# A change to a kernel

A Trainium2 kernel in Tile for eight cores. Each change is traced through the code before it is run; then its result is given, and at the end why.

## The inputs

From the reference program:

~~~python
kernel_name = 'mk_perceiver_d1_seqx_r2_476550'
~~~

The reference program's inputs, by name, type and shape, before any split over the cores:

~~~text
x: bfloat16 [1, 512, 512]
ctx_1024: bfloat16 [1, 8192, 512]
L0_xattn_in_proj_weight: bfloat16 [1536, 512]
L0_xattn_in_proj_bias: bfloat16 [1536]
L0_xattn_out_proj_weight: bfloat16 [512, 512]
L0_xattn_out_proj_bias: bfloat16 [512]
L0_attn_in_proj_weight: bfloat16 [1536, 512]
L0_attn_in_proj_bias: bfloat16 [1536]
L0_attn_out_proj_weight: bfloat16 [512, 512]
L0_attn_out_proj_bias: bfloat16 [512]
L0_ffn_W_gate: bfloat16 [512, 8]
L0_ffn_W_in: bfloat16 [8, 512, 2048]
L0_ffn_b_in: bfloat16 [8, 2048]
L0_ffn_W_out: bfloat16 [8, 2048, 512]
L0_ffn_b_out: bfloat16 [8, 512]
~~~

## The kernel

This version passes the check below. Parts that the changes do not touch are left out, as marked.

~~~python
from concourse import mybir
import concourse.bass as bass
F32 = mybir.dt.float32
BF = mybir.dt.bfloat16
I32 = mybir.dt.int32
U32 = mybir.dt.uint32
AF = mybir.ActivationFunctionType
OP = mybir.AluOpType
AX = mybir.AxisListType
ET = mybir.EngineType
PSUM = bass.MemoryType.PSUM
GROUPS = [list(range(8))]
SCALE = 1.0 / float(32.0 ** 0.5)
EPS = 1e-5
BIG = 4096.0
def input_shard_spec():
    return {}
def kernel(tc, ins, outs):
    nc = tc.nc
    V, A, G, T, S = nc.vector, nc.scalar, nc.gpsimd, nc.tensor, nc.sync
    xw = ins["L0_xattn_in_proj_weight"]
    xbias = ins["L0_xattn_in_proj_bias"]
    ctx = ins["ctx_1024"][0]
    x_in = ins["x"][0]
    with (
        tc.tile_pool(name="cst", bufs=1) as cst,
        tc.tile_pool(name="wk", bufs=2) as wk,
        tc.tile_pool(name="ps", bufs=1, space=PSUM) as ps,
    ):
        def psS():
            return ps.tile([128, 3, 512], F32, tag="S", name="S", bufs=2)
        def psM():
            return ps.tile([128, 512], F32, tag="M", name="M", bufs=1)
        def psMb():
            return ps.tile([128, 8, 128], BF, tag="M", name="Mb", bufs=1)
        def psA():
            return ps.tile([128, 512], F32, tag="acc", name="acc", bufs=1)
        iotaJ = cst.tile([128, 128], F32, name="iotaJ")
        G.iota(iotaJ[:], [[1, 128]], base=0, channel_multiplier=0, allow_small_or_imprecise_dtypes=True)
        iotaP = cst.tile([128, 1], F32, name="iotaP")
        G.iota(iotaP[:], [[0, 1]], base=0, channel_multiplier=1, allow_small_or_imprecise_dtypes=True)
        mhalf = cst.tile([128, 1], F32, name="mhalf")
        G.memset(mhalf[:], -0.5)
        onesb = cst.tile([128, 128], BF, name="onesb")
        V.memset(onesb[:], 1.0)
        Vaug = cst.tile([128, 8, 16, 33], BF, name="Vaug")
        G.memset(Vaug[:, :, :, 32:33], 1.0)
        payA = cst.tile([128, 3, 528], BF, name="payA")
        pay3 = cst.tile([128, 532], BF, name="pay3")
        G.memset(pay3[:, 528:532], 0.0)
        xs = cst.tile([128, 4, 512], BF, name="xs")
        WkT = cst.tile([128, 4, 512], BF, name="WkT")
        WqT = cst.tile([128, 4, 512], BF, name="WqT")
        WvT = cst.tile([128, 4, 512], BF, name="WvT")
        cT = cst.tile([128, 4, 1024], BF, name="cT")
        bqk = cst.tile([128, 2, 4], BF, name="bqk")
        bv_bc = cst.tile([128, 512], BF, name="bv_bc")
        with tc.manual_schedule(engines={ET.SP, ET.Activation}):
            S.dma_start_transpose(WkT[:, :, 0:128], xw[512:640, :])
            A.dma_start(out=xs[:, 0], in_=x_in[0:128, :])
            S.dma_start_transpose(WqT[:, :, 0:128], xw[0:128, :])
            A.dma_start(out=xs[:, 1], in_=x_in[128:256, :])
            pid_s = S.partition_id()
            S.dma_start_transpose(cT[:, :, 0:512], ctx[bass.ds(pid_s * 1024, 512), :])
            A.dma_start(out=bqk[:], in_=xbias[0:1024].rearrange("(s c p) -> p s c", p=128, s=2), allow_slow_non_contiguous=True)
            S.dma_start_transpose(cT[:, :, 512:1024], ctx[bass.ds(pid_s * 1024 + 512, 512), :])
            A.dma_start(out=xs[:, 2:4], in_=x_in[256:512, :].rearrange("(t p) e -> p t e", p=128))
            A.dma_start(out=bv_bc[:], in_=xbias[1024:1536].unsqueeze(0).to_broadcast([128, 512]))
            dmy = cst.tile([1, 1], F32, name="dmy")
            A.activation(dmy[:], onesb[0:1, 0:1], AF.Exp)
            S.dma_start_transpose(WvT[:], xw[1024:1536, :])
            S.dma_start_transpose(WkT[:, :, 128:512], xw[640:1024, :])
            S.dma_start_transpose(WqT[:, :, 128:512], xw[128:512, :])
            Wo2Tr = cst.tile([128, 4, 64], BF, name="Wo2Tr")
            S.dma_start_transpose(Wo2Tr[:], ins["L0_attn_out_proj_weight"][bass.ds(pid_s * 64, 64), :])
            xT = wk.tile([128, 4, 512], BF, name="xT", tag="bigB", bufs=1)
            S.dma_start_transpose(xT[:], x_in[:, :])
            WoT = cst.tile([128, 4, 512], BF, name="WoT")
            S.dma_start_transpose(WoT[:], ins["L0_xattn_out_proj_weight"][:, :])
            xs48 = cst.tile([48, 512], BF, name="xs48")
            for t in range(3):
                S.dma_start(out=xs48[16 * t:16 * t + 16, :], in_=x_in[bass.ds(pid_s * 16 + 128 * t, 16), :])
            Wv2 = cst.tile([128, 4, 512], BF, name="Wv2")
            aw = ins["L0_attn_in_proj_weight"].rearrange("(c j t d) e -> t j d c e", t=3, d=32, j=4)[2]
            ab = ins["L0_attn_in_proj_bias"].rearrange("(c j t d) -> t j d c", t=3, d=32, j=4)[2]
            bv2 = cst.tile([128, 4], BF, name="bv2")
            for j in range(4):
                S.dma_start(out=Wv2[32 * j:32 * j + 32, :], in_=aw[j])
            bo_col = cst.tile([128, 4], BF, name="bo_col")
            S.dma_start(out=bo_col[:], in_=ins["L0_xattn_out_proj_bias"].rearrange("(c p) -> p c", p=128), allow_slow_non_contiguous=True)
            Won = wk.tile([128, 4, 512], BF, name="Won", tag="bigA", bufs=1)
# ... lines 92 to 94 left out
            Wo2n = wk.tile([128, 4, 512], BF, name="Wo2n", bufs=1)
            S.dma_start(out=Wo2n[:], in_=ins["L0_attn_out_proj_weight"].rearrange("(c p) v -> p c v", p=128))
            bo2_col = cst.tile([128, 4], BF, name="bo2_col")
            S.dma_start(out=bo2_col[:], in_=ins["L0_attn_out_proj_bias"].rearrange("(c p) -> p c", p=128), allow_slow_non_contiguous=True)
            bo2r = cst.tile([1, 64], BF, name="bo2r")
            S.dma_start(out=bo2r[:], in_=ins["L0_attn_out_proj_bias"][bass.ds(pid_s * 64, 64)].unsqueeze(0))
            bo_row = cst.tile([1, 512], BF, name="bo_row")
            S.dma_start(out=bo_row[:], in_=ins["L0_xattn_out_proj_bias"][:].unsqueeze(0))
            Wg = cst.tile([128, 4, 8], BF, name="Wg")
            S.dma_start(out=Wg[:], in_=ins["L0_ffn_W_gate"].rearrange("(c p) e -> p c e", p=128))
            rowb = cst.tile([1, 512], BF, name="rowb")
            S.dma_start(out=rowb[:], in_=ins["L0_ffn_b_out"][bass.ds(pid_s, 1), :])
            b_in = cst.tile([1, 2048], BF, name="b_in")
            S.dma_start(out=b_in[:], in_=ins["L0_ffn_b_in"][bass.ds(pid_s, 1), :])
            Win = cst.tile([128, 4, 2048], BF, name="Win")
            S.dma_start(out=Win[:], in_=ins["L0_ffn_W_in"][bass.ds(pid_s, 1)].rearrange("o (c p) m -> p (o c) m", p=128))
            Wout = cst.tile([128, 16, 512], BF, name="Wout")
            S.dma_start(out=Wout[:], in_=ins["L0_ffn_W_out"][bass.ds(pid_s, 1)].rearrange("o (m p) d -> p (o m) d", p=128))
        pid_v = V.partition_id()
        def rsqrt(var, n):
            v = wk.tile([128, n], F32, name="rs_v", tag=f"rs_v{n}")
            V.tensor_scalar(v[:], var, EPS, None, OP.add)
            yi = wk.tile([128, n], I32, name="rs_i", tag=f"rs_i{n}")
            V.tensor_scalar(yi[:], v[:].bitcast(I32), -0.5, float(0x5F3759DF), OP.mult, OP.add)
            y = yi[:].bitcast(F32)
            for _ in range(2):
                t = wk.tile([128, n], F32, name="rs_t", tag=f"rs_t{n}")
                if n == 1:
                    V.scalar_tensor_tensor(t[:], y, v[:], y, OP.mult, OP.mult)
                else:
                    V.tensor_tensor(t[:], y, y, OP.mult)
                    V.tensor_tensor(t[:], t[:], v[:], OP.mult)
                V.tensor_scalar(t[:], t[:], -0.5, 1.5, OP.mult, OP.add)
                y2 = wk.tile([128, n], F32, name="rs_y", tag=f"rs_y{n}", bufs=3)
                V.tensor_tensor(y2[:], y, t[:], OP.mult)
                y = y2[:]
            return y
        def layernorm(dst, src, pool=False):
            st = wk.tile([128, 6], F32, name="bn_s", bufs=4)
            V.bn_stats(st[:], src)
            mv = wk.tile([128, 2], F32, name="bn_m", bufs=4)
            V.bn_aggr(mv[:], st[:])
            if pool:
                ve = wk.tile([128, 1], F32, name="bn_e", bufs=4)
                V.tensor_scalar(ve[:], mv[:, 1:2], EPS, None, OP.add)
                rt = wk.tile([128, 1], F32, name="bn_r", bufs=4)
                G.tensor_tensor(rt[:], ve[:], mhalf[:], OP.pow)
# ... lines 142 to 145 left out
        def transpose4(src, name, eng=None):
            pt = psMb()
            for c in range(4):
                T.transpose(pt[:, c], src[:, c * 128:(c + 1) * 128], ident[:])
            dst = wk.tile([128, 4, 128], BF, name=name)
            V.tensor_copy(dst[:], pt[:, 0:4])
            return dst
        xnT = cst.tile([128, 4, 512], BF, name="xnT")
        KT = cst.tile([128, 4, 1024], BF, name="KT")
        QT = cst.tile([128, 4, 512], BF, name="QT")
        xn = {}
        def ln_x(t):
            xn[t] = wk.tile([128, 512], BF, name="xn", bufs=4)
            layernorm(xn[t][:], xs[:, t], pool=True)
        def tr_x(t):
            pt = psMb()
            for c in range(4):
                T.transpose(pt[:, c], xn[t][:, c * 128:(c + 1) * 128], ident[:])
            V.tensor_copy(xnT[:, :, t * 128:(t + 1) * 128], pt[:, 0:4])
        def k_proj(g, n):
            m = psM()
            for c in range(4):
                T.matmul(m[:], lhsT=WkT[:, c, g * 128:(g + 1) * 128], rhs=cT[:, c, n * 512:(n + 1) * 512], start=(c == 0), stop=(c == 3))
                if c < 3:
                    yield
            V.tensor_scalar(KT[:, g, n * 512:(n + 1) * 512], m[:], bqf[:, 1, g:g + 1], None, OP.add)
        def q_proj(g, q0, q1):
            m = psM()
            n = (q1 - q0) * 128
            for c in range(4):
                T.matmul(m[:, 0:n], lhsT=WqT[:, c, g * 128:(g + 1) * 128], rhs=xnT[:, c, q0 * 128:q1 * 128], start=(c == 0), stop=(c == 3))
                if c < 3:
                    yield
            V.tensor_scalar(QT[:, g, q0 * 128:q1 * 128], m[:, 0:n], bqf[:, 0, g:g + 1], None, OP.add)
        last_pro = [None]
        def after(ins, prev, why):
            tc.add_manual_dep(ins.ins, prev.ins.name, mybir.DependencyInfo(mybir.DependencyClass.NoSync, mybir.DependencyReason.DATA), reason=why)
        def v_proj(g, n):
            m = psM()
            for k in range(4):
                kt = n * 4 + k
                for c in range(4):
                    mm = T.matmul(m[:, k * 128:(k + 1) * 128], lhsT=cT[:, c, kt * 128:(kt + 1) * 128], rhs=WvT[:, c, g * 128:(g + 1) * 128], start=(c == 0), stop=(c == 3))
                if k < 3:
                    yield
            V.tensor_tensor(Vaug[:, n * 4:n * 4 + 4, 4 * g:4 * g + 4, 0:32], m[:].rearrange("p (k h d) -> p k h d", d=32, h=4),
                            bv_bc[:, g * 128:(g + 1) * 128].rearrange("p (h d) -> p h d", d=32).unsqueeze(1).to_broadcast([128, 4, 4, 32]), OP.add)
        NA = 3
        banksA = [(g, kt, j) for g in range(4) for kt in range(8) for j in range(4)]
        banksB = [(g, hf, j) for g in range(4) for hf in range(2) for j in range(4)]
        units = [(0, banksA[i:i + 3]) for i in range(0, 128, 3)] + [(1, banksB[i:i + 3]) for i in range(0, 32, 3)]
        nA = 43
        accs = [None]
        def emit_qk(u):
            s = psS()
            ph, bk = units[u]
            n = len(bk)
            p = wk.tile([128, 3, 512], BF, name="P", bufs=4)
            if ph == 0:
                for b, (g, kt, j) in enumerate(bk):
                    T.matmul(s[:, b, 0:384], lhsT=KT[32 * j:32 * j + 32, g, kt * 128:(kt + 1) * 128], rhs=QT[32 * j:32 * j + 32, g, 0:384], start=True, stop=True)
                A.activation(p[:, 0:n, 0:384], s[:, 0:n, 0:384], AF.Exp, scale=SCALE)
            else:
                for kt in range(4):
                    for b, (g, hf, j) in enumerate(bk):
                        k0 = (hf * 4 + kt) * 128
                        T.matmul(s[:, b, kt * 128:(kt + 1) * 128], lhsT=KT[32 * j:32 * j + 32, g, k0:k0 + 128],
                                 rhs=QT[32 * j:32 * j + 32, g, 384:512], start=True, stop=True)
                A.activation(p[:, 0:n], s[:, 0:n], AF.Exp, scale=SCALE)
            return p
        def emit_av(p, b, ph, bank):
            g, k, j = bank
            if k == 0 and j == 0:
                accs[0] = psA()
            ac = accs[0]
            if ph == 0:
                for qb in range(3):
                    T.matmul(ac[:, (qb * 4 + j) * 33:(qb * 4 + j + 1) * 33], lhsT=p[:, b, qb * 128:(qb + 1) * 128], rhs=Vaug[:, k, 4 * g + j, :],
                             start=(k == 0 and j == 0 and qb == 0), stop=(k == 7 and j == 3 and qb == 2), skip_group_check=True)
                if k == 7 and j == 3:
                    av = ac[:, 0:396].rearrange("p (q h d) -> p q h d", d=33, h=4)
                    V.tensor_copy(payA[:, :, g * 128:(g + 1) * 128].rearrange("p q (h d) -> p q h d", d=32), av[:, :, :, 0:32])
                    V.tensor_copy(payA[:, :, 512 + 4 * g:516 + 4 * g], av[:, :, :, 32])
                    if g == 3:
                        reduce_own()
                    return True
                return False
            for kt in range(4):
                T.matmul(ac[:, j * 33:(j + 1) * 33], lhsT=p[:, b, kt * 128:(kt + 1) * 128], rhs=Vaug[:, k * 4 + kt, 4 * g + j, :],
                         start=(k == 0 and j == 0 and kt == 0), stop=(k == 1 and j == 3 and kt == 3), skip_group_check=True)
            if k == 1 and j == 3:
                av = ac[:, 0:132].rearrange("p (h d) -> p h d", d=33)
                ev = (lambda o, i: A.copy(o, i)) if g == 3 else (lambda o, i: V.tensor_copy(o, i))
                ev(pay3[:, g * 128:(g + 1) * 128].rearrange("p (h d) -> p h d", d=32), av[:, :, 0:32])
                ev(pay3[:, 512 + 4 * g:516 + 4 * g], av[:, :, 32])
                return True
            return False
        parts = {}
        def exchange(out, src, **pat):
            read = [src] if "reduce" in pat else []
            with tc.collective(replica_groups=GROUPS, shared_outs=[out], shared_ins=read, sems=1) as cc:
                (r,) = cc.sems
                n = cc.remote_dma_broadcast_einops(out, src, remote_sem=r, **pat)
                cc.wait_inc(r, n, acquire=[out], acquire_for_writing=read)
        own8 = []
        def reduce_own():
            own8.append(cst.tile([48, 528], BF, name="own8"))
            exchange(own8[0][:], payA[:], reduce="R (S a) t f -> S (t a) f", op=OP.add)
        payW = cst.tile([128, 6, 64], BF, name="payW")
        payB = cst.tile([128, 3, 64], BF, name="payB")
        base48 = cst.tile([48, 8, 64], BF, name="base48")
        WcTr = cst.tile([128, 4, 64], BF, name="WcTr")
        allW = cst.tile([128, 8, 6, 64], BF, name="allW")
        def center_v(c):
            if True:
                st = wk.tile([128, 6], F32, name="bn_s", bufs=4)
                V.bn_stats(st[:], Wv2[:, c])
                mv = wk.tile([128, 2], F32, name="bn_m", bufs=4)
                V.bn_aggr(mv[:], st[:])
                V.tensor_scalar(Wv2[:, c], Wv2[:, c], mv[:, 0:1], None, OP.subtract)
        def w_comb():
            m = psM()
            for ec in range(4):
                for c in range(4):
                    T.matmul(m[:, ec * 64:(ec + 1) * 64], lhsT=Wv2[:, c, ec * 128:(ec + 1) * 128], rhs=Wo2Tr[:, c, :], start=(c == 0), stop=(c == 3))
            for c in range(4):
                T.matmul(m[:, 256:320], lhsT=bv2[:, c:c + 1].to_broadcast([128, 128]), rhs=Wo2Tr[:, c, :], start=(c == 0), stop=False)
            T.matmul(m[:, 256:320], lhsT=onesb[0:1, :], rhs=bo2r[:], start=False, stop=True)
            V.tensor_copy(WcTr[:], m[:, 0:256].rearrange("p (c f) -> p c f", f=64))
            V.tensor_copy(payW[:, 5], m[:, 256:320])
        def g_comb():
            m = psM()
            for hc in range(4):
# ... lines 279 to 290 left out
        GX = cst.tile([128, 4, 32], BF, name="GX")
        TH = cst.tile([128, 4, 16], BF, name="TH")
        GO = cst.tile([128, 4, 32], BF, name="GO")
        lgx = cst.tile([128, 2, 2, 8], F32, name="lgx")
        x48T = cst.tile([128, 4, 48], BF, name="x48T")
        bcw = cst.tile([128, 8], F32, name="bcw")
        def hilo(dst, both, shape, name):
            f = wk.tile(shape, F32, name=name, bufs=1)
            V.tensor_reduce(f[:], both, AX.X, OP.add)
            V.tensor_copy(dst[0], f[:])
            V.tensor_tensor(dst[1], f[:], dst[0], OP.subtract)
        def gate1():
            m = psM()
            for c in range(4):
                T.matmul(m[:, 0:8], lhsT=onesb[:], rhs=Wg[:, c, :], start=(c == 0), stop=(c == 3))
            mean = wk.tile([128, 8], F32, name="wgm", bufs=1)
            V.tensor_scalar(mean[:], m[:, 0:8], 1.0 / 512, None, OP.mult)
            f = wk.tile([128, 4, 8], F32, name="wgf", bufs=1)
            V.tensor_tensor(f[:], Wg[:], mean[:].unsqueeze(1).to_broadcast([128, 4, 8]), OP.subtract)
            V.tensor_copy(GX[:, :, 0:8], f[:])
            V.tensor_tensor(GX[:, :, 8:16], f[:], GX[:, :, 0:8], OP.subtract)
        def gate2():
            m = psM()
            for vc in range(4):
                for c in range(4):
                    T.matmul(m[:, vc * 16:(vc + 1) * 16], lhsT=Wo2n[:, c, vc * 128:(vc + 1) * 128], rhs=GX[:, c, 0:16], start=(c == 0), stop=(c == 3))
            hilo((TH[:, :, 0:8], TH[:, :, 8:16]), m[:, 0:64].rearrange("p (v i e) -> p v e i", e=8, i=2), [128, 4, 8], "thf")
        def gate3():
            m = psM()
            for ec in range(4):
                for c in range(4):
                    T.matmul(m[:, ec * 16:(ec + 1) * 16], lhsT=Wv2[:, c, ec * 128:(ec + 1) * 128], rhs=TH[:, c, :], start=(c == 0), stop=(c == 3))
            for c in range(4):
                T.matmul(m[:, 64:80], lhsT=bv2[:, c:c + 1].to_broadcast([128, 128]), rhs=TH[:, c, :], start=(c == 0), stop=False)
            for c in range(4):
                T.matmul(m[:, 64:80], lhsT=bo2_col[:, c:c + 1].to_broadcast([128, 128]), rhs=GX[:, c, 0:16], start=False, stop=(c == 3))
            hilo((GX[:, :, 16:24], GX[:, :, 24:32]), m[:, 0:64].rearrange("p (v i e) -> p v e i", e=8, i=2), [128, 4, 8], "gxf")
            V.tensor_reduce(bcw[:], m[:, 64:80].rearrange("p (i e) -> p e i", i=2), AX.X, OP.add)
        def gate4():
            m = psM()
            for hc in range(4):
                for c in range(4):
                    T.matmul(m[:, hc * 32:(hc + 1) * 32], lhsT=Won[:, c, hc * 128:(hc + 1) * 128], rhs=GX[:, c, :], start=(c == 0), stop=(c == 3))
            for t in range(2):
# ... lines 335 to 337 left out
                for c in range(4):
                    T.matmul(m[0:n, 128 + t * 32:128 + (t + 1) * 32], lhsT=bo_col[:, c:c + 1].to_broadcast([128, n]), rhs=GX[:, c, :], start=False, stop=(c == 3))
            gd = GO[:].rearrange("p h (k i e) -> p (h k) i e", k=2, i=2)
            hilo((gd[:, :, 0, :], gd[:, :, 1, :]), m[:, 0:128].rearrange("p (h i e) -> p h e i", i=2, e=8), [128, 8, 8], "gof")
            for t in range(2):
                n = 48 if t == 0 else 128
                V.tensor_reduce(lgx[0:n, t], m[0:n, 128 + t * 32:160 + t * 32].rearrange("p (k i e) -> p k e i", k=2, i=2), AX.X, OP.add)
                V.tensor_tensor(lgx[0:n, t, 0, :], lgx[0:n, t, 0, :], bcw[0:n], OP.add)
        def x48_tr():
            pt = psMb()
            for c in range(4):
                T.transpose(pt[:, c, 0:48], xs48[:, c * 128:(c + 1) * 128], ident[0:48, 0:48])
            V.tensor_copy(x48T[:], pt[:, 0:4, 0:48])
        payX = cst.tile([48, 780], F32, name="payX")
        allX = cst.tile([128, 3, 780], F32, name="allX")
        x2_3 = cst.tile([128, 512], F32, name="x2_3")
        x2n_3 = cst.tile([128, 512], BF, name="x2n_3")
        mask_3 = cst.tile([128, 8], BF, name="mask_3")
        comb_3 = cst.tile([128, 8], F32, name="comb_3")
# ... lines 357 to 360 left out
        posm = cst.tile([128, 4, 8], F32, name="posm")
        sel = cst.tile([128, 4, 128], BF, name="sel")
        def rs(var):
            n = var.shape[0]
            ve = wk.tile([n, 1], F32, name=f"bn_e{n}", bufs=4)
            V.tensor_scalar(ve[:], var, EPS, None, OP.add)
            rt = wk.tile([n, 1], F32, name=f"bn_r{n}", bufs=4)
            G.tensor_tensor(rt[:], ve[:], mhalf[0:n], OP.pow)
            return rt[:]
        def stats(src):
            n = src.shape[0]
            st = wk.tile([n, 6], F32, name=f"bn_s{n}", bufs=4)
            V.bn_stats(st[:], src)
            mv = wk.tile([n, 2], F32, name=f"bn_m{n}", bufs=4)
            V.bn_aggr(mv[:], st[:])
            return mv
        def x1_mm(xps, n, oT, res):
            T.matmul(xps, lhsT=onesb[0:1, 0:n], rhs=bo_row[:], start=True, stop=False)
            T.matmul(xps, lhsT=ident[0:n, 0:n], rhs=res, start=False, stop=False)
            for c in range(4):
                T.matmul(xps, lhsT=oT[:, c, :], rhs=WoT[:, c, :], start=False, stop=(c == 3))
        def u_mm(m, n, oT, base):
            T.matmul(m, lhsT=ident[0:n, 0:n], rhs=base, start=True, stop=False)
            for c in range(4):
                T.matmul(m, lhsT=oT[:, c, :], rhs=allW[:, :, c, :], start=False, stop=(c == 3))
        def g_mm(g, n, oT):
            for c in range(4):
                T.matmul(g[0:n, 0:32], lhsT=oT[:, c, :], rhs=GO[:, c, :], start=(c == 0), stop=(c == 3))
        def mk_x1b(x1b, xps, n):
            V.tensor_tensor(x1b.rearrange("p (r f) -> p r f", f=64), xps.rearrange("p (r f) -> p r f", f=64), allW[0:n, :, 5, :], OP.add)
        def logits(g, n, lx, r1, mdst):
            ab = wk.tile([n, 2, 8], F32, name=f"ab{n}", bufs=1)
            V.tensor_reduce(ab[:], g[0:n, 0:32].rearrange("p (k i e) -> p k e i", k=2, i=2), AX.X, OP.add)
            V.tensor_tensor(ab[:], ab[:], lx, OP.add)
            lg = wk.tile([n, 8], F32, name=f"lg{n}", bufs=1)
            V.scalar_tensor_tensor(lg[:], ab[:, 1, :], r1, ab[:, 0, :], OP.mult, OP.add)
            mx = wk.tile([n, 8], F32, name=f"mx{n}", bufs=1)
            V.max(mx[:], lg[:])
            V.tensor_scalar(mdst, lg[:], mx[:, 1:2], None, OP.is_ge)
            return lg, mx
        def weights(lg, mx, r2, msk, cdst, n):
            sm = wk.tile([n, 1], F32, name=f"sm{n}", bufs=1)
            V.tensor_tensor(sm[:], mx[:, 0:1], mx[:, 1:2], OP.add)
            ar = wk.tile([n, 8], F32, name=f"ar{n}", bufs=1)
            V.tensor_scalar(ar[:], lg[:], 2.0, sm[:], OP.mult, OP.subtract)
            V.tensor_scalar(ar[:], ar[:], r2, 0.5, OP.mult, OP.mult)
            th = wk.tile([n, 8], F32, name=f"th{n}", bufs=1)
            A.activation(th[:], ar[:], AF.Tanh)
            V.tensor_scalar(th[:], th[:], 0.5, 0.5, OP.mult, OP.add)
            V.tensor_tensor(cdst, th[:], msk, OP.mult)
        def positions(qbs):
            p = psA()
            off = wk.tile([128, len(qbs), 8], F32, name=f"off{len(qbs)}", bufs=1)
            for i, qb in enumerate(qbs):
                second = qb % 2 == 1
                T.matmul(p[:, i * 8:i * 8 + 8], lhsT=tri[:], rhs=mask[qb], start=True, stop=not second)
                if second:
                    T.matmul(p[:, i * 8:i * 8 + 8], lhsT=onesb[:], rhs=mask[qb - 1], start=False, stop=True)
                V.tensor_scalar(off[:, i], mask[qb], -BIG, BIG, OP.mult, OP.add)
            V.tensor_tensor(posm[:, qbs[0]:qbs[0] + len(qbs)], p[:, 0:8 * len(qbs)].rearrange("p (i e) -> p i e", e=8), off[:], OP.add)
            for qb in qbs:
                V.tensor_scalar(sel[:, qb], iotaJ[:], posm[:, qb, bass.ds(pid_v, 1)], None, OP.is_equal)
        def chain_own():
            ov = own8[0]
            rl = wk.tile([48, 16], F32, name="rl48", bufs=1)
            V.reciprocal(rl[:], ov[:, 512:528])
            on = wk.tile([48, 512], BF, name="on", bufs=1)
            V.tensor_tensor(on[:].rearrange("p (h d) -> p h d", d=32), ov[:, 0:512].rearrange("p (h d) -> p h d", d=32), rl[:].unsqueeze(2).to_broadcast([48, 16, 32]), OP.mult)
            yield 1
            pt = psMb()
            for c in range(4):
                T.transpose(pt[:, c, 0:48], on[:, c * 128:(c + 1) * 128], ident[0:48, 0:48])
            oT = wk.tile([128, 4, 48], BF, name="oT48", bufs=1)
            V.tensor_copy(oT[:], pt[:, 0:4, 0:48])
            yield 1
            m = psM()
            xps = m[0:48, :]
            x1_mm(xps, 48, oT, xs48[:])
            yield 1
            mv = stats(xps)
            r1 = rs(mv[:, 1:2])
            x1b = wk.tile([48, 512], F32, name="x1b48", tag="x1b", bufs=1)
            mk_x1b(x1b[:], xps, 48)
            yield 1
            m = psM()
            u_mm(m[0:48, :], 48, oT, base48[:])
            yield 1
            x2o = payX[:, 0:512]
            V.scalar_tensor_tensor(x2o, m[0:48, :], r1, x1b[:], OP.mult, OP.add)
            g = psM()
            g_mm(g, 48, oT)
            mo = payX[:, 768:772].bitcast(BF)
            lg, mx = logits(g, 48, lgx[0:48, 0], r1, mo)
            mv2 = stats(x2o)
            r2 = rs(mv2[:, 1:2])
            yield 99
            V.tensor_scalar(payX[:, 512:768].bitcast(BF), x2o, mv2[:, 0:1], r2, OP.subtract, OP.mult)
            weights(lg, mx, r2, mo, payX[:, 772:780], 48)
        def chain3():
            qb = 3
            pt = parts[qb]
            ls = wk.tile([128, 16], F32, name="ls", bufs=1)
            V.tensor_reduce(ls[:], pt[:, :, 512:528].rearrange("p r h -> p h r"), AX.X, OP.add)
            rl = wk.tile([128, 16], F32, name="rl", bufs=1)
            V.reciprocal(rl[:], ls[:])
            rh = wk.tile([128, 512], BF, name="rh", bufs=1)
            V.tensor_copy(rh[:].rearrange("p (h d) -> p h d", d=32), rl[:].unsqueeze(2).to_broadcast([128, 16, 32]))
            big = psS()
            lps, sps, xps = big[:, 0], big[:, 1], big[:, 2]
            for c in range(4):
                for r in range(8):
                    T.matmul(sps[:, c * 128:(c + 1) * 128], lhsT=pt[:, r, c * 128:(c + 1) * 128], rhs=ident[:], start=(r == 0), stop=(r == 7))
                if c == 1:
                    for cc in range(4):
                        T.matmul(lps[:, cc * 128:(cc + 1) * 128], lhsT=rh[:, cc * 128:(cc + 1) * 128], rhs=ident[:], start=True, stop=True)
            lb = wk.tile([128, 512], F32, name="lb", tag="lb", bufs=1)
            A.copy(lb[:], lps)
            oT = wk.tile([128, 4, 128], BF, name="oT", bufs=1)
# ... lines 479 to 488 left out
            x1b = wk.tile([128, 512], F32, name="x1b", tag="x1b", bufs=1)
# ... lines 490 to 501 left out
        def moe(sb):
# ... lines 503 to 514 left out
            xg = wk.tile([128, 4, 128], BF, name="xg")
# ... lines 516 to 521 left out
            h = wk.tile([128, 16, 128], BF, name="h", tag="bigB", bufs=1)
            third = {}
            def win(g):
                if g == 2:
                    third[0] = psM()
                o = third[0][:] if g == 2 else big[:, g % 3]
                for k in range(4):
                    mt = g * 4 + k
                    if g >= 2:
                        T.matmul(o[:, k * 128:(k + 1) * 128], lhsT=b_in[0:1, mt * 128:(mt + 1) * 128], rhs=onesb[0:1, :], start=(k == 0), stop=False, skip_group_check=True)
                    for c in range(4):
                        T.matmul(o[:, k * 128:(k + 1) * 128], lhsT=Win[:, c, mt * 128:(mt + 1) * 128], rhs=xg[:, c, :], start=False, stop=(c == 3), skip_group_check=True)
                A.activation(h[:, g * 4:g * 4 + 4].rearrange("p k j -> p (k j)"), o, AF.Gelu)
            def wout(g):
                for k in range(4):
                    mt = g * 4 + k
                    T.matmul(big[:, 2], lhsT=h[:, mt, :], rhs=Wout[:, mt, :], start=False, stop=(mt == 15))
# ... lines 539 to 548 left out
            wout(1)
            yield "o1"
            wout(2)
            wout(3)
            yp = wk.tile([128, 512], BF, name="yp")
# ... lines 554 to 556 left out
        def moe_send(sb):
            every = wk.tile([128, 8, 512], BF, name="yall", tag="parts", bufs=3)
            exchange(every[:], yps[sb][:], repeat="R p f -> S p R f")
            yall[sb] = every
        selT = {}
        def sel_sw(qb):
            sw = wk.tile([128, 8, 128], BF, name="sw", bufs=3)
            for e in range(8):
                V.tensor_scalar(sw[:, e], iotaJ[:], posm[:, qb, e:e + 1], comb[qb][:, e:e + 1], OP.is_equal, OP.mult)
            return sw
        def sel_tr(qb, sw, pt):
            for e in range(8):
                T.transpose(pt[:, e], sw[:, e], ident[:])
            st = wk.tile([128, 8, 128], BF, name="st", tag="P", bufs=4)
            A.copy(st[:, 0:4], pt[:, 0:4])
            V.tensor_copy(st[:, 4:8], pt[:, 4:8])
            selT[qb] = st
        def final(qb, m):
            for e in range(8):
                T.matmul(m, lhsT=selT[qb][:, e, :], rhs=yall[qb // 2][:, e, :], start=(e == 0), stop=(e == 7))
            r = wk.tile([128, 512], BF, name="res")
            V.tensor_tensor(r[:], m, x2[qb], OP.add)
            S.dma_start(out=outs[0][0][qb * 128:(qb + 1) * 128, :], in_=r[:])
        nu = len(units)
        bg = []
        def once(*fns):
            for f in fns:
                f()
            yield from ()
        def whole(gen):
            for _ in gen:
                pass
            yield from ()
        bg.append((0, whole(v_proj(0, 0))))
        bg.append((1, v_proj(0, 1)))
        bg.append((3, once(lambda: tr_x(3))))
        bg.append((4, q_proj(0, 3, 4)))
        for g in (1, 2, 3):
            bg += [(5, k_proj(g, 0)), (5, q_proj(g, 0, 4)), (5, v_proj(g, 0)), (5, k_proj(g, 1)), (5, v_proj(g, 1))]
        bg.append((20, once(x48_tr)))
        bg.append((30, once(w_comb)))
        bg.append((30, once(gate1)))
        bg.append((30, once(g_comb)))
        bg.append((30, once(gate2)))
        bg.append((45, once(gate3)))
        bg.append((46, once(gate4)))
        warm = [None]
        def keep_warm(m, n):
            for _ in range(n):
                T.matmul(m, lhsT=onesb[:], rhs=WkT[:, 0, 0:m.shape[1]], start=False, stop=True, skip_group_check=True)
        chains = [[48, 0, chain_own(), False]]
        def step_chain(c, u):
            try:
                r = next(c[2])
                c[0] = u + r
            except StopIteration:
                c[2] = None
        bqf = cst.tile([128, 2, 4], F32, name="bqf")
        bo_f = cst.tile([128, 4], F32, name="bo_f")
        ident = cst.tile([128, 128], BF, name="ident")
        tri = cst.tile([128, 128], BF, name="tri")
        with tc.manual_schedule(engines={ET.PE, ET.DVE, ET.Activation, ET.Pool}):
            if True:
                V.tensor_scalar(ident[:], iotaJ[:], iotaP[:], None, OP.is_equal)
                V.tensor_scalar(tri[:], iotaJ[:], iotaP[:], None, OP.is_gt)
                wrm = psA()
                for i in range(40):
                    T.matmul(wrm[:, 0:128], lhsT=onesb[:], rhs=onesb[:], start=True, stop=True)
                rr = []
                for t in range(4):
                    xn[t] = wk.tile([128, 512], BF, name="xn", bufs=4)
                def ln_stats(t):
                    st = wk.tile([128, 6], F32, name="bn_s", bufs=4)
                    V.bn_stats(st[:], xs[:, t])
                    mv = wk.tile([128, 2], F32, name="bn_m", bufs=4)
                    V.bn_aggr(mv[:], st[:])
                    ve = wk.tile([128, 1], F32, name="bn_e", bufs=4)
                    V.tensor_scalar(ve[:], mv[:, 1:2], EPS, None, OP.add)
                    rt = wk.tile([128, 1], F32, name="bn_r", bufs=4)
                    G.tensor_tensor(rt[:], ve[:], mhalf[:], OP.pow)
                    rr.append((mv, rt))
                def ln_app(t):
                    V.tensor_scalar(xn[t][:], xs[:, t], rr[t][0][:, 0:1], rr[t][1][:], OP.subtract, OP.mult)
                ln_stats(0)
                ln_stats(1)
                V.tensor_copy(bqf[:], bqk[:])
                ln_stats(2)
                ln_app(0)
# ... lines 645 to 647 left out
                for t in range(3):
                    if t == 2:
                        pt2 = s0[:, 2].bitcast(BF).rearrange("p (c q) -> p c q", q=128)
                    else:
                        pt = ps.tile([128, 8, 128], BF, tag="M" if t == 0 else "acc", name="Mb", bufs=1)
                        pt2 = pt[:]
                    for c in range(4):
                        T.transpose(pt2[:, c], xn[t][:, c * 128:(c + 1) * 128], ident[:])
                    V.tensor_copy(xnT[:, :, t * 128:(t + 1) * 128], pt2[:, 0:4])
                for c in range(4):
                    T.matmul(s0[:, 0, 0:384], lhsT=WqT[:, c, 0:128], rhs=xnT[:, c, 0:384], start=(c == 0), stop=(c == 3))
                V.tensor_scalar(QT[:, 0, 0:384], s0[:, 0, 0:384], bqf[:, 0, 0:1], None, OP.add)
                ln_stats(3)
                for n in range(2):
                    for c in range(4):
                        last_pro[0] = T.matmul(s0[:, 1 + n], lhsT=WkT[:, c, 0:128], rhs=cT[:, c, n * 512:(n + 1) * 512], start=(c == 0), stop=(c == 3))
                    if n == 0:
                        A.activation(KT[:, 0, 0:256], s0[:, 1, 0:256], AF.Identity, bias=bqf[:, 1, 0:1])
                        V.tensor_scalar(KT[:, 0, 256:512], s0[:, 1, 256:512], bqf[:, 1, 0:1], None, OP.add)
                        ptile0 = emit_qk(0)
                        ln_app(3)
                    else:
                        V.tensor_scalar(KT[:, 0, 512:1024], s0[:, 2], bqf[:, 1, 0:1], None, OP.add)
            if True:
                ptile = {0: ptile0}
                for u in range(nu + 2):
                    if 0 < u < nu:
                        ptile[u] = emit_qk(u)
                    rest = []
                    if u >= 2:
                        ph, bk = units[u - 2]
                        todo = list(enumerate(bk))
                        while todo:
                            b, bank = todo.pop(0)
                            if emit_av(ptile[u - 2], b, ph, bank):
                                break
                        rest = todo
                    left = 2
                    did = 0
                    while left and bg and bg[0][0] <= u:
                        try:
                            next(bg[0][1])
                            left -= 1
                            did += 1
                        except StopIteration:
                            bg.pop(0)
                            did += 1
                            left = 0
                    if not bg and chains[0][2] is not None and u >= chains[0][0]:
                        step_chain(chains[0], u)
                    for b, bank in rest:
                        emit_av(ptile[u - 2], b, ph, bank)
                    if u >= 2 and did < 2 and u < nu:
                        keep_warm(accs[0][:, 400:512], 6)
                    if u in (22, 24, 26, 28):
                        center_v((u - 22) // 2)
            every3 = wk.tile([128, 8, 532], BF, name="parts", tag="parts", bufs=3)
            parts[3] = every3
            with tc.collective(replica_groups=GROUPS, shared_outs=[every3[:], allX[:]], sems=2) as cc:
                r3, rx = cc.sems
                n3 = cc.remote_dma_broadcast_einops(every3[:], pay3[:], remote_sem=r3, repeat="R p f -> S p R f")
                while chains[0][2] is not None:
                    step_chain(chains[0], 0)
                nx = cc.remote_dma_broadcast_einops(allX[:], payX[:], remote_sem=rx, repeat="R (t a) f -> S (R a) t f", sizes={"t": 3})
                cc.wait_inc(r3, n3, acquire=[every3[:]])
                cc.wait_inc(rx, nx, acquire=[allX[:]])
            m0, m1, c3 = moe(0), moe(1), chain3()
            def go(gen, n=1):
                for _ in range(n):
                    next(gen, None)
            A.activation(dmy[:], onesb[0:1, 0:1], AF.Gelu)
            go(m0)
            idle = psM()
            T.matmul(idle[:], lhsT=onesb[:], rhs=WkT[:, 0, :], start=True, stop=True)
            keep_warm(idle[:], 9)
            go(c3, 2)
            positions([0, 1, 2])
# ... lines 725 to 736 left out
            pt = ps.tile([128, 8, 128], BF, tag="acc", name="Mb", bufs=1)
# ... lines 738 to 740 left out
            pt = ps.tile([128, 8, 128], BF, tag="acc", name="Mb", bufs=1)
            sel_tr(1, sw1, pt)
            go(m1)
            pt = ps.tile([128, 8, 128], BF, tag="acc", name="Mb", bufs=1)
# ... lines 745 to 747 left out
            pt = ps.tile([128, 8, 128], BF, tag="acc", name="Mb", bufs=1)
# ... lines 749 to 757 left out
~~~

## The check

Each version is built for the chip and then run in the instruction-level simulator with its race detector on. The run must end, and the outputs must be finite and agree with the reference within bounds. A version can fail by a data race, a semaphore race, a deadlock, NaN or inf, wrong values, a read of memory that it has not written, or a refusal by the build. The simulator fills memory that was never written with NaN and refuses most reads of bytes that still belong to an earlier tile. Tile gives a tile its slot at its first write; tiles of one tag take their slots in the order in which the code first writes them, while other ready work may be reordered; a deadlock over slots is found when the kernel is built. The race detector takes semaphore waits and drains, with what follows from them, as order. Queue order serves between TensorE's matmuls and transposes, except in the row-tile case below; on another engine it does not order a compute instruction's write after an earlier compute instruction's read, whatever the distance. It also counts as data races, when nothing orders them, two engines on one PSUM bank and 32-partition quadrant, reads included; two matmuls from different row tiles of one tiling mode into one bank and quadrant; and two Pool instructions in which different Q7 cores both read or both write the same 16 partitions, the cores being counted from each operand's start partition. A wait on an engine's compute instruction covers its earlier compute instructions. Most reads of SBUF or PSUM bytes last written under another tensor's name are refused, padding included.

## Change 1, to the kernel above

~~~diff
--- before.py
+++ after.py
@@ -29,9 +29,12 @@
     ):
         def psS():
             return ps.tile([128, 3, 512], F32, tag="S", name="S", bufs=2)
+        halves = [None, 0]
         def psM():
+            halves[0] = None
             return ps.tile([128, 512], F32, tag="M", name="M", bufs=1)
         def psMb():
+            halves[0] = None
             return ps.tile([128, 8, 128], BF, tag="M", name="Mb", bufs=1)
         def psA():
             return ps.tile([128, 512], F32, tag="acc", name="acc", bufs=1)
@@ -162,39 +165,37 @@
             for c in range(4):
                 T.transpose(pt[:, c], xn[t][:, c * 128:(c + 1) * 128], ident[:])
             V.tensor_copy(xnT[:, :, t * 128:(t + 1) * 128], pt[:, 0:4])
+        def half():
+            if halves[0] is None:
+                m = psM()
+                halves[0] = m
+            halves[1] ^= 1
+            return halves[0][:, halves[1] * 256:halves[1] * 256 + 256]
         def k_proj(g, n):
-            m = psM()
-            for c in range(4):
-                T.matmul(m[:], lhsT=WkT[:, c, g * 128:(g + 1) * 128], rhs=cT[:, c, n * 512:(n + 1) * 512], start=(c == 0), stop=(c == 3))
-                if c < 3:
-                    yield
-            V.tensor_scalar(KT[:, g, n * 512:(n + 1) * 512], m[:], bqf[:, 1, g:g + 1], None, OP.add)
+            m = half()
+            for c in range(4):
+                T.matmul(m, lhsT=WkT[:, c, g * 128:(g + 1) * 128], rhs=cT[:, c, n * 256:(n + 1) * 256], start=(c == 0), stop=(c == 3))
+            V.tensor_scalar(KT[:, g, n * 256:(n + 1) * 256], m, bqf[:, 1, g:g + 1], None, OP.add)
         def q_proj(g, q0, q1):
-            m = psM()
             n = (q1 - q0) * 128
-            for c in range(4):
-                T.matmul(m[:, 0:n], lhsT=WqT[:, c, g * 128:(g + 1) * 128], rhs=xnT[:, c, q0 * 128:q1 * 128], start=(c == 0), stop=(c == 3))
-                if c < 3:
-                    yield
-            V.tensor_scalar(QT[:, g, q0 * 128:q1 * 128], m[:, 0:n], bqf[:, 0, g:g + 1], None, OP.add)
+            m = half()[:, 0:n]
+            for c in range(4):
+                T.matmul(m, lhsT=WqT[:, c, g * 128:(g + 1) * 128], rhs=xnT[:, c, q0 * 128:q1 * 128], start=(c == 0), stop=(c == 3))
+            V.tensor_scalar(QT[:, g, q0 * 128:q1 * 128], m, bqf[:, 0, g:g + 1], None, OP.add)
         last_pro = [None]
         def after(ins, prev, why):
             tc.add_manual_dep(ins.ins, prev.ins.name, mybir.DependencyInfo(mybir.DependencyClass.NoSync, mybir.DependencyReason.DATA), reason=why)
         def v_proj(g, n):
-            m = psM()
-            for k in range(4):
-                kt = n * 4 + k
-                for c in range(4):
-                    mm = T.matmul(m[:, k * 128:(k + 1) * 128], lhsT=cT[:, c, kt * 128:(kt + 1) * 128], rhs=WvT[:, c, g * 128:(g + 1) * 128], start=(c == 0), stop=(c == 3))
-                if k < 3:
-                    yield
-            V.tensor_tensor(Vaug[:, n * 4:n * 4 + 4, 4 * g:4 * g + 4, 0:32], m[:].rearrange("p (k h d) -> p k h d", d=32, h=4),
-                            bv_bc[:, g * 128:(g + 1) * 128].rearrange("p (h d) -> p h d", d=32).unsqueeze(1).to_broadcast([128, 4, 4, 32]), OP.add)
-        NA = 3
-        banksA = [(g, kt, j) for g in range(4) for kt in range(8) for j in range(4)]
+            m = half()
+            for k in range(2):
+                kt = n * 2 + k
+                for c in range(4):
+                    T.matmul(m[:, k * 128:(k + 1) * 128], lhsT=cT[:, c, kt * 128:(kt + 1) * 128], rhs=WvT[:, c, g * 128:(g + 1) * 128], start=(c == 0), stop=(c == 3))
+            V.tensor_tensor(Vaug[:, n * 2:n * 2 + 2, 4 * g:4 * g + 4, 0:32], m.rearrange("p (k h d) -> p k h d", d=32, h=4),
+                            bv_bc[:, g * 128:(g + 1) * 128].rearrange("p (h d) -> p h d", d=32).unsqueeze(1).to_broadcast([128, 2, 4, 32]), OP.add)
         banksB = [(g, hf, j) for g in range(4) for hf in range(2) for j in range(4)]
-        units = [(0, banksA[i:i + 3]) for i in range(0, 128, 3)] + [(1, banksB[i:i + 3]) for i in range(0, 32, 3)]
-        nA = 43
+        banksA = [(g, t, j) for g in range(4) for t in range(6) for j in range(4)]
+        units = [(0, banksA[i:i + 3]) for i in range(0, 96, 3)] + [(1, banksB[i:i + 3]) for i in range(0, 32, 3)]
         accs = [None]
         def emit_qk(u):
             s = psS()
@@ -202,9 +203,20 @@
             n = len(bk)
             p = wk.tile([128, 3, 512], BF, name="P", bufs=4)
             if ph == 0:
-                for b, (g, kt, j) in enumerate(bk):
-                    T.matmul(s[:, b, 0:384], lhsT=KT[32 * j:32 * j + 32, g, kt * 128:(kt + 1) * 128], rhs=QT[32 * j:32 * j + 32, g, 0:384], start=True, stop=True)
-                A.activation(p[:, 0:n, 0:384], s[:, 0:n, 0:384], AF.Exp, scale=SCALE)
+                segs = []
+                for b, (g, t, j) in enumerate(bk):
+                    lo = 0
+                    i = 0
+                    while lo < 4:
+                        kt, q0 = divmod(4 * t + lo, 3)
+                        w = min(3 - q0, 4 - lo)
+                        segs.append((i, b, g, j, kt, q0, lo, w))
+                        lo += w
+                        i += 1
+                for i, b, g, j, kt, q0, lo, w in sorted(segs):
+                    T.matmul(s[:, b, lo * 128:(lo + w) * 128], lhsT=KT[32 * j:32 * j + 32, g, kt * 128:(kt + 1) * 128],
+                             rhs=QT[32 * j:32 * j + 32, g, q0 * 128:(q0 + w) * 128], start=True, stop=True)
+                A.activation(p[:], s[:], AF.Exp, scale=SCALE)
             else:
                 for kt in range(4):
                     for b, (g, hf, j) in enumerate(bk):
@@ -219,10 +231,11 @@
                 accs[0] = psA()
             ac = accs[0]
             if ph == 0:
-                for qb in range(3):
-                    T.matmul(ac[:, (qb * 4 + j) * 33:(qb * 4 + j + 1) * 33], lhsT=p[:, b, qb * 128:(qb + 1) * 128], rhs=Vaug[:, k, 4 * g + j, :],
-                             start=(k == 0 and j == 0 and qb == 0), stop=(k == 7 and j == 3 and qb == 2), skip_group_check=True)
-                if k == 7 and j == 3:
+                for i in range(4):
+                    kt, qb = divmod(4 * k + i, 3)
+                    T.matmul(ac[:, (qb * 4 + j) * 33:(qb * 4 + j + 1) * 33], lhsT=p[:, b, i * 128:(i + 1) * 128], rhs=Vaug[:, kt, 4 * g + j, :],
+                             start=(k == 0 and j == 0 and i == 0), stop=(k == 5 and j == 3 and i == 3), skip_group_check=True)
+                if k == 5 and j == 3:
                     av = ac[:, 0:396].rearrange("p (q h d) -> p q h d", d=33, h=4)
                     V.tensor_copy(payA[:, :, g * 128:(g + 1) * 128].rearrange("p q (h d) -> p q h d", d=32), av[:, :, :, 0:32])
                     V.tensor_copy(payA[:, :, 512 + 4 * g:516 + 4 * g], av[:, :, :, 32])
@@ -374,10 +387,11 @@
             mv = wk.tile([n, 2], F32, name=f"bn_m{n}", bufs=4)
             V.bn_aggr(mv[:], st[:])
             return mv
-        def x1_mm(xps, n, oT, res):
-            T.matmul(xps, lhsT=onesb[0:1, 0:n], rhs=bo_row[:], start=True, stop=False)
-            T.matmul(xps, lhsT=ident[0:n, 0:n], rhs=res, start=False, stop=False)
-            for c in range(4):
+        def x1_mm(xps, n, oT, res, part=None):
+            if part != 1:
+                T.matmul(xps, lhsT=onesb[0:1, 0:n], rhs=bo_row[:], start=True, stop=False)
+                T.matmul(xps, lhsT=ident[0:n, 0:n], rhs=res, start=False, stop=False)
+            for c in {0: (0,), 1: (1, 2, 3), None: range(4)}[part]:
                 T.matmul(xps, lhsT=oT[:, c, :], rhs=WoT[:, c, :], start=False, stop=(c == 3))
         def u_mm(m, n, oT, base):
             T.matmul(m, lhsT=ident[0:n, 0:n], rhs=base, start=True, stop=False)
@@ -435,7 +449,9 @@
             yield 1
             m = psM()
             xps = m[0:48, :]
-            x1_mm(xps, 48, oT, xs48[:])
+            x1_mm(xps, 48, oT, xs48[:], 0)
+            yield 1
+            x1_mm(xps, 48, oT, xs48[:], 1)
             yield 1
             mv = stats(xps)
             r1 = rs(mv[:, 1:2])
@@ -583,28 +599,31 @@
             for f in fns:
                 f()
             yield from ()
-        def whole(gen):
-            for _ in gen:
-                pass
-            yield from ()
-        bg.append((0, whole(v_proj(0, 0))))
-        bg.append((1, v_proj(0, 1)))
-        bg.append((3, once(lambda: tr_x(3))))
-        bg.append((4, q_proj(0, 3, 4)))
+        def bg_add(step, fn, *args):
+            bg.append((step, once(lambda: fn(*args))))
+        bg_add(0, v_proj, 0, 0)
+        bg_add(0, v_proj, 0, 1)
+        bg_add(2, v_proj, 0, 2)
+        bg_add(3, v_proj, 0, 3)
+        bg_add(4, tr_x, 3)
+        bg_add(5, q_proj, 0, 3, 4)
         for g in (1, 2, 3):
-            bg += [(5, k_proj(g, 0)), (5, q_proj(g, 0, 4)), (5, v_proj(g, 0)), (5, k_proj(g, 1)), (5, v_proj(g, 1))]
-        bg.append((20, once(x48_tr)))
-        bg.append((30, once(w_comb)))
-        bg.append((30, once(gate1)))
-        bg.append((30, once(g_comb)))
-        bg.append((30, once(gate2)))
-        bg.append((45, once(gate3)))
-        bg.append((46, once(gate4)))
+            t = 8 * g
+            order = [(k_proj, g, 0), (q_proj, g, 0, 2), (q_proj, g, 2, 4), (v_proj, g, 0), (k_proj, g, 1), (v_proj, g, 1), (k_proj, g, 2), (v_proj, g, 2), (k_proj, g, 3), (v_proj, g, 3)]
+            for i, o in enumerate(order):
+                bg_add(t - 4 + (i * 8) // 10, *o)
+        bg_add(27, x48_tr)
+        bg_add(28, w_comb)
+        bg_add(29, gate1)
+        bg_add(30, g_comb)
+        bg_add(31, gate2)
+        bg_add(32, gate3)
+        bg_add(33, gate4)
         warm = [None]
         def keep_warm(m, n):
             for _ in range(n):
                 T.matmul(m, lhsT=onesb[:], rhs=WkT[:, 0, 0:m.shape[1]], start=False, stop=True, skip_group_check=True)
-        chains = [[48, 0, chain_own(), False]]
+        chains = [[37, 0, chain_own(), False]]
         def step_chain(c, u):
             try:
                 r = next(c[2])
@@ -682,25 +701,22 @@
                             if emit_av(ptile[u - 2], b, ph, bank):
                                 break
                         rest = todo
-                    left = 2
                     did = 0
-                    while left and bg and bg[0][0] <= u:
-                        try:
-                            next(bg[0][1])
-                            left -= 1
-                            did += 1
-                        except StopIteration:
-                            bg.pop(0)
-                            did += 1
-                            left = 0
+                    while bg and bg[0][0] <= u:
+                        for _ in bg.pop(0)[1]:
+                            pass
+                        did += 1
+                    if not bg:
+                        halves[0] = None
                     if not bg and chains[0][2] is not None and u >= chains[0][0]:
                         step_chain(chains[0], u)
+                        did += 1
                     for b, bank in rest:
                         emit_av(ptile[u - 2], b, ph, bank)
-                    if u >= 2 and did < 2 and u < nu:
-                        keep_warm(accs[0][:, 400:512], 6)
-                    if u in (22, 24, 26, 28):
-                        center_v((u - 22) // 2)
+                    if u >= 2 and did == 0 and u < nu:
+                        keep_warm(accs[0][:, 400:512], 8)
+                    if u in (18, 20, 22, 24):
+                        center_v((u - 18) // 2)
             every3 = wk.tile([128, 8, 532], BF, name="parts", tag="parts", bufs=3)
             parts[3] = every3
             with tc.collective(replica_groups=GROUPS, shared_outs=[every3[:], allX[:]], sems=2) as cc:
~~~

### Trace

1. The diff in order.
 - `halves = [None, 0]`; `psM` and `psMb` (tag M, one bank, bufs=1) clear `halves[0]`.
 - New `half()` hands out columns 0:256 or 256:512 of one M tile.
 - `k_proj`, `q_proj` and `v_proj` become plain functions on half banks: 256 K columns, at most 256 Q columns, two kt.
 - `banksA` becomes (g, t, j) with six t; phase 0 has 96 banks in 32 units. `NA` and `nA` go.
 - `emit_qk` phase 0 packs four (kt, qb) blocks into 512 columns; `emit_av` unpacks them into tag acc.
 - `x1_mm` gains `part`; `chain_own` splits it with a yield.
 - `bg` gets new steps through `bg_add`; `whole` goes; the chain starts at 37.
 - The loop drains all due work, clears `halves[0]` when `bg` is empty, counts a chain step in `did`, runs 8 warm matmuls, and centres at u 18 to 24.

2. Can `half()` return a tile whose slot has passed on? First call: `halves[0]` is None, `psM()` clears it and it is then set; index 1 gives columns 256:512, the next gives 0:256. A third call reuses 256:512 of the same tile, a tracked overwrite after the DVE read. `tr_x(3)` and `x48_tr` go through `psMb`, and `w_comb` through `psM`, so the next `half()` allocates anew. The direct `ps.tile(... tag="M" if t == 0 ...)` runs in the prologue, before any `half()`. After the last `bg` item none is called.

3. Does the second half's `start` spoil the first half? The Trainium skill's PSUM page says `first_mm` clears bits over the whole 2 KiB bank on the quadrants written, not data. Each projection now runs its four c to `stop` before another is emitted, so no open group loses bits it still needs. In `v_proj` k=0 finishes before k=1 starts. PE writing one half while DVE reads the other would be a bank conflict, but both are one tile, and Tile serialises a same-bank pair of two engines within a tensor. Every DVE read covers only written columns: 256, or `0:n` with n=128 or 256.

4. Is the packing complete? `divmod(4*t + lo, 3)`: t=0 gives (kt0, q0, w3) and (kt1, q0, w1); t=1 gives (kt1, q1, w2) and (kt2, q0, w2); t=2 gives (kt2, q2, w1) and (kt3, q0, w3); t=5 gives (kt6, q2, w1) and (kt7, q0, w3). The 24 blocks are covered once and the widths add to 4, so `A.activation(p[:], s[:], ...)` reads 1536 written columns. 96 is a multiple of 3, so n=3 in each phase 0 unit and no bank of `s` is left empty. `segs` tuples are integers, so the sort works.

5. Could different row tiles meet in one bank? Each b is its own 512-column bank and carries one j, so its two segments use the same row tile 32j. The next use of that slot, with another j, follows the ScalarE read. The second segment's `start=True` leaves the first segment's finished data in place.

6. `emit_av`: `p[:, b, i*128]` pairs with the same divmod, so block i meets its own kt and qb. The only `start` is k=0, j=0, i=0 in `ac`; other columns find clear bits, overwrite once and then add. For j=0, i=3 at k=0 is (kt1, qb0), which adds onto i=0. At k=5, j=3, i=3 all 8 kt have reached 12 × 33 = 396 columns, and evacuation follows. 24 banks per g is 8 units, so that is the last bank of its unit and `rest` is empty.

7. Are K, Q and V written before their readers are emitted? With t=8g the items fall at t-4, t-4, t-3, t-2, t-1, t, t, t+1, t+2, t+3.
 - QK of unit t at u=t needs kt 0 and 1: k0 at t-4, q at t-4 and t-3. Unit t+1 needs kt 2: k1 at t-1. Unit t+4 needs kt 4 and 5: k2 at t. Unit t+5 reaches kt 6: k3 at t+2.
 - AV of unit t+m is at u=t+m+2: m=0 needs v0 (t-2), m=1 v1 (t), m=4 v2 (t+1), m=5 v3 (t+3).
 - Group 0 has v0 and v1 at 0, v2 at 2, v3 at 3; AV of unit 4, the first on kt 4, comes at u=6. `emit_qk(0)` in the prologue reads kt 0 and 1, columns 0:256, which the ScalarE instruction has just written.
 - Head of line: `q_proj(0,3,4)` at 5 holds the g=1 items of step 4 until u=5, still before u=8. `tr_x(3)` at 4 precedes every read of `xnT` columns 384:512.

8. Do the weight steps keep their order? `center_v(0..3)` run at u 18, 20, 22, 24; `w_comb` reads `Wv2` at 28, `gate3` at 32. `w_comb`, `gate1`, `g_comb`, `gate2`, `gate3`, `gate4` keep their sequence. `g_comb` (partly left out) is at 30. `reduce_own` comes from unit 31 at u=33. In the old loop each projection after `v_proj(0, 0)` took two trips, so `g_comb` came near u=38 and `reduce_own` at 44; any exchange in `g_comb` keeps its place ahead.

9. Chain: `bg` empties at u=33, where `gate4` fills `lgx`; `own8` exists from the same u. Steps: 37 normalise, 38 transpose, 39 part 0, 40 part 1, 41 stats, 42 `u_mm`, 43 logits and `yield 99`; the remainder runs in the collective block. The loop ends at u=44, so it fits. Between parts 0 and 1 the M bank has an open group; `bg` is empty, and warm matmuls go to acc, so nothing clears its bits. Part 1 does c 1 to 3, with `stop` at 3.

10. `keep_warm` uses `accs[0][:, 400:512]`, beyond column 396, set by u=2, and nobody reads it. `bg_add` binds fn and args per call, so no late-binding fault; `once` runs its function on the first `next`. Nothing printed uses `NA`, `nA` or `whole`. Collectives wait on all cores' sends, which come earlier in each core's identical order, so moving them creates no cycle in the printed lines.

11. Weighing: no fault follows from a printed line. The riskiest access is the shared bank behind `half()`, closed by whole-group emission plus same-tile bank tracking; next is the K and V timetable, closed by the counts in step 7. The left-out lines of `g_comb` and `gate4` leave some doubt. The forecast is a pass.

Verdict before the run: it passes the check (chance of passing: 86 in 100).

### Result

The version passed the check.

## Why change 1 passed

A near version deadlocked:

~~~text
concourse.bass_interp.DeadlockException: Deadlock detected!
Tile Mb_451 (needed by I-452, InstMatmult from kernel.py::163) is waiting for a slot of tag 'M' of pool 'ps' (bufs=1); all of that tag's slots are held by M_341.
If the tiles on a line above must be live at the same time, raise bufs= for their tag or give some of them another tag.
Core 0, ins I-453, InstMatmult from kernel.py::163 deadlocked waiting for instruction I-452, InstMatmult from kernel.py::163 to start in instruction I-453
Core 0, ins I-454, InstMatmult from kernel.py::163 deadlocked waiting for instruction I-453, InstMatmult from kernel.py::163 to start in instruction I-454
[cut]
~~~

From that version to this one (the hunks that bear on the fault; 3 others are left out):

~~~diff
--- before.py
+++ after.py
@@ -30,7 +30,10 @@
         def psS():
             return ps.tile([128, 3, 512], F32, tag="S", name="S", bufs=2)
+        halves = [None, 0]
         def psM():
+            halves[0] = None
             return ps.tile([128, 512], F32, tag="M", name="M", bufs=1)
         def psMb():
+            halves[0] = None
             return ps.tile([128, 8, 128], BF, tag="M", name="Mb", bufs=1)
         def psA():
@@ -163,8 +166,8 @@
                 T.transpose(pt[:, c], xn[t][:, c * 128:(c + 1) * 128], ident[:])
             V.tensor_copy(xnT[:, :, t * 128:(t + 1) * 128], pt[:, 0:4])
-        halves = [None, 0]
         def half():
             if halves[0] is None:
-                halves[0] = psM()
+                m = psM()
+                halves[0] = m
             halves[1] ^= 1
             return halves[0][:, halves[1] * 256:halves[1] * 256 + 256]
~~~

The easiest place to break was the one-slot tag M (`bufs=1`), now shared by half tiles kept in `halves[0]` and by whole tiles from `psM` and `psMb`. A cached half tile must not be used again once a newer M tile has been asked for. `halves[0] = None` inside both allocators guarantees that: after `tr_x(3)` takes its tile from `psMb()`, `q_proj(0, 3, 4)` finds None and allocates afresh. In `half()`, `m = psM()` followed by `halves[0] = m` sets the cache after the clear.

The near version lacked both clears. Its message shows Mb_451, needed by a matmul instruction, waiting for tag M while M_341 holds the only slot. Line 163 of that version is the `T.transpose` of `tr_x`, the first line printed in the hunk at -163, so Mb_451 is `tr_x(3)`'s tile and M_341 the half tile taken before it: the old half tile, cached across it, was still to be written and read by later projections, so it could not be released before them, while those queue on TensorE behind the transposes. The rule comes from the message: one slot, held by a tile still live.

Three further hunks between the two versions are not printed, so what else differed cannot be read here.

The rest holds by count: 24 blocks per head in six groups of four, and K, Q and V emitted before their readers.

On a chip. No chip run of this version is shown, and a pass in the simulator leaves that open.

The trace in hindsight. The forecast was right. Step 2 decided it: the clears in `psM` and `psMb` force a new tile after `tr_x(3)`, the very point the near version's deadlock turns on, though the step names a slot that "has passed on" rather than a deadlock. Step 7 holds: `tr_x` is due at 4 and `q_proj(0,3,4)` at 5, and the drain loop stops there at u=4, so the g=1 items start at u=5. False: the reason in step 10, "Collectives wait on all cores' sends". `cc.wait_inc` itself holds no engine here: this core's later accesses to the acquired buffers wait, and in the `reduce=` exchange each receiver pulls, so the count is of the peers' reads. Its conclusion, no cycle, is borne out by the pass. Steps 1 and 4 recount correctly: 24 blocks, 96 banks, 32 units. Step 8 rested on left-out lines of `g_comb`; the pass settles that doubt for the simulator.

To carry over. When several work items cache and share a tile of a one-slot tag, check that every other allocation of that tag drops the cached tile, and that the cache is set after the drop.
